# A change to a kernel

A Trainium2 kernel in raw Bass. Each change is traced through the code before it is run; then its result is given, and at the end why.

## The inputs

From the reference program:

~~~python
kernel_name = 'mk_hybrid_d1_jaxref_r8_8e816c'
~~~

The reference program's inputs, by name, type and shape:

~~~text
L0_attn_a_x: float32 [16, 256, 128]
L0_attn_a_Wq: float32 [128, 128]
L0_attn_a_bq: float32 [128]
L0_attn_a_Wk: float32 [128, 128]
L0_attn_a_bk: float32 [128]
L0_attn_a_Wv: float32 [128, 128]
L0_attn_a_bv: float32 [128]
L0_attn_a_Wo: float32 [128, 128]
L0_attn_a_bo: float32 [128]
L0_attn_a_W1: float32 [128, 512]
L0_attn_a_b1: float32 [512]
L0_attn_a_W2: float32 [512, 128]
L0_attn_a_b2: float32 [128]
L0_attn_a_g1: float32 [128]
L0_attn_a_beta1: float32 [128]
L0_attn_a_g2: float32 [128]
L0_attn_a_beta2: float32 [128]
L0_attn_b_Wq: float32 [128, 1024]
L0_attn_b_bq: float32 [1024]
L0_attn_b_Wk: float32 [128, 1024]
L0_attn_b_bk: float32 [1024]
L0_attn_b_Wv: float32 [128, 1024]
L0_attn_b_bv: float32 [1024]
L0_attn_b_Wo: float32 [1024, 128]
L0_attn_b_bo: float32 [128]
L0_ffn_Wqkv: float32 [384, 128]
L0_ffn_bqkv: float32 [384]
L0_ffn_Wo: float32 [128, 128]
L0_ffn_bo: float32 [128]
L0_ffn_g1: float32 [128]
L0_ffn_be1: float32 [128]
L0_ffn_g2: float32 [128]
L0_ffn_be2: float32 [128]
L0_ffn_Wg: float32 [8, 128]
L0_ffn_W1: float32 [8, 128, 512]
L0_ffn_b1: float32 [8, 512]
L0_ffn_W2: float32 [8, 512, 128]
L0_ffn_b2: float32 [8, 128]
~~~

## The kernel

This version passes the check below. Parts that the changes do not touch are left out, as marked.

~~~python
from contextlib import ExitStack
import numpy as np
import concourse.bass as bass
from concourse import mybir
F32 = mybir.dt.float32
I32 = mybir.dt.int32
U32 = mybir.dt.uint32
ALU = mybir.AluOpType
ACT = mybir.ActivationFunctionType
AX = mybir.AxisListType
P = 128
D = 128
S, B = 16, 256
T = S * B
NT = T // P
PAIRS = NT // 2
HA = 16
HM, DM = 4, 32
HB, DB = 16, 64
F = 512
FC = F // P
E = 8
ET = (T + E * (P - 1)) // P
EW = F + F + D
ZS = 9
ROOM = (ET + 2) * P
DROP = 4
PAY = 2 * D + 1
HAT = 0.125
ROW = 1.0 / (D * HAT)
EPS = 1e-5
NOWHERE = 1 << 20
GUARD_RUN = 4
PAYS = 5
K_SEEN = 9
EARLY = (K_SEEN * 2 * P - E * (P - 1)) // P
OTHERS = ET - EARLY
def pipeline(eng, n, depth, unroll, body, first):
    assert first >= depth - 1 and (n - first) % unroll == 0
    def peeled(i):
        body(i, i, lambda k: 0 <= i - k < n, lambda k, slots=unroll: (i - k) // slots)
    for i in range(first):
        peeled(i)
    if n > first:
        with eng.Fori(0, (n - first) // unroll) as j:
            for u in range(first, first + unroll):
                body(j * unroll + u, u, lambda k: True,
                     lambda k, slots=unroll: j * (unroll // slots) + (u - k) // slots)
    for i in range(n, n + depth - 1):
        peeled(i)
def after(eng, sem, count):
    if not (isinstance(count, int) and count <= 0):
        eng.wait_ge(sem, count)
def build(nc, A, out):
    ctx = ExitStack()
    with ctx:
        def sb(name, shape, dt=F32):
            return ctx.enter_context(nc.sbuf_tensor(name, shape, dt))
        def sem(name):
            return ctx.enter_context(nc.semaphore(name))
        bank = [ctx.enter_context(nc.psum_tensor(f"bank{b}", [P, 512], F32)) for b in range(4)]
        wide = ctx.enter_context(nc.psum_tensor("wide", [P, 2048], F32))
        bank += [wide[:, 512 * b:512 * (b + 1)] for b in range(4)]
        x1_dram = nc.dram_tensor("x1_dram", [T, D], F32)
        x2_dram = nc.dram_tensor("x2_dram", [T, D], F32)
        x3_dram = nc.dram_tensor("x3_dram", [T, D], F32)
        sorted_dram = [nc.dram_tensor(f"sorted{n}_dram", [P + E * ROOM, PAY], F32) for n in range(2)]
# ... lines 68 to 110 left out
        ones2 = ones[:, :].unsqueeze(1).to_broadcast([P, 2, P])
        def spin(pe, to, count):
            for _ in range(count):
                nc.tensor.matmul(to[:, 0:2 * P], ones[:, :], ones2, start=True, stop=True)
# ... lines 115 to 173 left out
        HALF = 3 * HB * DB
# ... lines 175 to 193 left out
        ZS_OVER_PAY = {5: 11, 7: 12}
        def zs(k):
            at = PAYS * 2 * PAY + k * PAY if k < 5 else 2 * PAY + (k - 5) * PAY
            return rows_e[:, at:at + PAY]
# ... lines 198 to 205 left out
        def on(engine):
            def add(f):
                programs[engine].append(f)
                return f
            return add
# ... lines 211 to 224 left out
            def select(out_, in_, pattern, base, mult, op, fill):
                return nc.gpsimd.affine_select(out=out_, in_=in_, compare_op=op, fill=fill, base=base,
                                               pattern=pattern, channel_multiplier=mult)
# ... lines 228 to 257 left out
        def row(v):
            return v.rearrange("(a n) -> a n", a=1)
        def column(v):
            return v.rearrange("(n a) -> n a", a=1)
        X_PARTS = ((0, 2), (2, 4), (4, 16), (16, 32))
# ... lines 263 to 276 left out
        def bias_rows(half):
            return f["b1"].rearrange("(h e) n -> h (e n)", h=2)[half:half + 1].to_broadcast([P, E // 2 * F])
# ... lines 279 to 306 left out
        def _(act):
            for dst, src in loads_a:
                act.dma_start(dst, src).then_inc(w_a_in, 16)
# ... lines 310 to 313 left out
        hat_kept = sem("hat_kept")
# ... lines 315 to 318 left out
        def _(dve):
            nc.vector.memset(v_r[:, :, :, P:P + 1], 1.0).then_inc(rows_made, 1)
            dve.wait_ge(w_q_in, 16 * len(loads_q))
            nc.vector.tensor_scalar_add(row_a[0:1, 0:2 * D], row_a[0:1, 0:2 * D], 1.0).then_inc(rows_made, 1)
# ... lines 323 to 337 left out
        HAT_BANK, HAT_BANK_B = (4, 5), (6, 7)
        HATS_FIRST = 10
        def hat(width, lhsT, rhs, bias, dst, **kw):
            return dict(width=width, parts=[(0, width, [(lhsT, rhs)] + ([(spread[:, :], bias)] if bias is not None else []))],
                        dst=dst, **kw)
        hats_a = [hat(3 * D, centre[:, :], wa_raw[:, :], row_a[:, :], wa_qkv[:, :]),
                  hat(F, fold_a[:, :], wa1_raw[:, :], row_a2[:, :], wa1[:, :])]
        N_A = len(hats_a)
        CONST_STEPS = 19
# ... lines 347 to 361 left out
        N_T = N_A + len(hats_f) + len(hats_b)
# ... lines 363 to 370 left out
        N_F = N_A + len(hats_f)
        N_HATS = N_F + len(hats_b)
        def hat_bank(n):
            if N_A <= n < N_A + HATS_FIRST:
                return bank[1 + n % 3]
            if N_A <= n < N_F:
                return bank[1 + n % 2]
            return bank[(HAT_BANK if n < N_A else HAT_BANK_B)[n % 2]]
        def hat_products(pe, jobs, first):
            for n, job in enumerate(jobs, first):
                to = hat_bank(n)
                back = 2 if N_A + 2 <= n < N_A + HATS_FIRST else 1
                after(pe, hat_kept, max(n - back, job.get("after", 0)))
                for at, lhsT, eye in job.get("turns", []):
                    last = nc.tensor.transpose(to[:, at:at + lhsT.shape[0]], lhsT, eye)
                for at, w, factors in job.get("parts", []):
                    for m, (lhsT, rhs) in enumerate(factors):
                        last = nc.tensor.matmul(to[:, at:at + w], lhsT, rhs, start=(m == 0), stop=(m == len(factors) - 1))
                last.then_inc(hat_done, 1)
        def with_bias(job):
            return "rows" in job or "cols" in job
        def hat_copies(eng, jobs, first, of_vector=False):
            for n, job in enumerate(jobs, first):
                if with_bias(job) != of_vector:
                    continue
                eng.wait_ge(hat_done, n + 1)
                after(eng, hat_kept, n)
                src = hat_bank(n)[:, 0:job["width"]]
                dst = job["dst"]
                def shaped(x):
                    return x.rearrange("p (n d) -> p n d", n=dst.shape[1]) if len(dst.shape) == 3 else x
                if "rows" in job:
                    copy = nc.vector.scalar_tensor_tensor(out=dst, in0=shaped(job["rows"]), scalar=ROW, in1=shaped(src),
                                                          op0=ALU.mult, op1=ALU.add)
                elif "cols" in job:
                    copy = nc.vector.tensor_tensor(dst, shaped(src), job["cols"].unsqueeze(2).to_broadcast([P, 4, P]),
                                                   ALU.add)
                else:
                    copy = nc.scalar.activation(dst, shaped(src), ACT.Copy, scale=job.get("scale", 1.0))
                copy.then_inc(hat_kept, 1)
        @on("tensor")
        def _(pe):
            pe.wait_ge(const_step, 2)
            spin(pe, bank[7], 5)
            pe.wait_ge(eyes_made, 1)
            pe.wait_ge(w_q_in, 16 * len(loads_q))
            pe.wait_ge(rows_made, 2)
            hat_products(pe, hats_a[:1], 0)
        @on("scalar")
        def _(act):
            hat_copies(act, hats_a[:1], 0)
        def tile(x, n):
            return x[:, bass.ds(n, 1), :].rearrange("p a d -> p (a d)")
        def both(x, n):
            return x[:, bass.ds(n * 2, 2), :]
        def bn(sources, slot, at, done):
            for n, x in enumerate(sources):
                last = nc.vector.bn_stats(stats[:, slot, at + n, :], x)
            last.then_inc(done, 1)
# ... lines 430 to 434 left out
        AT, KS = bank[6][:, 256:512], bank[7][:, 256:256 + P + 1]
        WH = wide[:, 0:1024]
        NDW = P + HA
        A_LAST = PAIRS - 1
        def first_of_two(p, after_next=False):
            return 2 * p + 1
        def second_of_two(p):
            return 2 * p + 2
        GUARDS_AT = (4, 5)
        def write_guard(act, n):
            to = sorted_dram[n][0:E * ROOM, :].rearrange("(e r) d -> e r d", r=ROOM)[:, 0:P, :]
            finite = A["L0_attn_a_x"].rearrange("s b d -> (s b d)")[0:E * P * PAY].rearrange("(e r d) -> e r d", e=E, r=P)
            act.dma_start(to.rearrange("e (a r) d -> e a (r d)", r=GUARD_RUN),
                          finite.rearrange("e (a r) d -> e a (r d)", r=GUARD_RUN)).then_inc(guarded, 16)
        @on("tensor")
        def _(pe):
            g = a_s
            pe.wait_ge(hat_kept, 1)
            def body(i, s, has, lap):
                if has(1):
# ... lines 455 to 462 left out
                if has(7):
                    p = i - 7
                    if p == 0:
                        pe.wait_ge(hat_kept, N_A)
                    pe.wait_ge(g["z1"], p + 1)
                    pe.wait_ge(g["zt"], min(i, PAIRS))
# ... lines 469 to 643 left out
            def aggregate(sem_, p, at, c, made):
                dve.wait_ge(g[sem_], first_of_two(p))
                for t in range(2):
                    last = nc.vector.bn_aggr(mvs[:, c, at + t, :], stats[:, p % 3, at + t, :])
                last.then_inc(g[sem_], 1)
# ... lines 649 to 752 left out
            def times_row(dst, src, row_, op):
                return nc.gpsimd.tensor_tensor(dst, src, row_[:, :].unsqueeze(1).to_broadcast([P, 2, D]), op)
# ... lines 755 to 799 left out
        def _(sp):
            g = a_s
            rows = x1_dram[:, :].rearrange("(h p s) d -> p h s d", p=P, s=S)
            def body(i, s, has, lap):
                sp.wait_ge(g["xo"], second_of_two(i))
                sp.dma_start(rows[:, :, i:i + 1, :].rearrange("p h a d -> p h (a d)"),
                             xout[:, i % 3, :, :]).then_inc(a_stored[i % 3], 16)
            pipeline(sp, PAIRS, 1, 1, body, PAIRS)
        HATS_LATE = {PAIRS + 1: (10, 12), PAIRS + 2: (12, 14), PAIRS + 3: (14, 16), PAIRS + 4: (16, 17)}
        assert len(hats_f) == HATS_LATE[PAIRS + 4][1]
        @on("scalar")
        def _(act):
            act.wait_ge(w_o_in, 16 * len(loads_o))
            act.wait_ge(a_s["w2"], PAIRS)
            act.dma_start(bias_b1[1], bias_rows(1)).then_inc(w_o_in, 16)
        @on("vector")
        def _(dve):
            hat_copies(dve, hats_f[7:HATS_FIRST], N_A + 7, of_vector=True)
        def hats_between(n, i):
            lo, hi = HATS_LATE[i] if n == 0 and i in HATS_LATE else (0, 0)
            return hats_f[lo:hi], N_A + lo
        G_PARTS = ((0, 2), (2, 12), (12, 22), (22, 32))
# ... lines 822 to 830 left out
        LAST = (PAIRS - 1) % 3
        M_BODIES = PAIRS + 9
        PAY_X_BY_DVE, MEANS_BY_DVE = PAIRS - 4, PAIRS - 5
        def clear_p(dve, hats):
            dve.wait_ge(hat_kept, hats)
            nc.vector.memset(p_t[:, :, :, :], 0.0).then_inc(p_cleared, 1)
        def clear_k(pool, sem_, count):
            pool.wait_ge(sem_, count)
            nc.gpsimd.memset(k_x[:, :, :, :], 0.0).then_inc(k_cleared, 1)
        r_step, tabled = (sem("r_" + k) for k in ("step", "tabled"))
        LIST_1, LIST_2 = 10, 17
        ROUND = 3.0 * 2 ** 29
        assert P == 128
        REPEAT = 16
        assert ET - NT < REPEAT <= NT - EARLY
        def full_counts(dve, n, counts):
            nc.vector.scalar_tensor_tensor(out=full[:, :], in0=counts, scalar=-(P - 1) / 2, in1=rooms[:, :], op0=ALU.add,
                                           op1=ALU.subtract).then_inc(r_step, 1)
        def early_list(dve, n, part):
# ... lines 850 to 880 left out
            elif part == 8:
                dve.wait_ge(r_step, made + 9)
                nc.vector.tensor_copy(first_row[:, 0:EARLY], first_f[:, 0:EARLY]).then_inc(tabled, 1)
                nc.vector.tensor_reduce(out=owner_f[:, 0:EARLY], in_=passed_1[:, :, 1:], axis=AX.X, op=ALU.add).then_inc(r_step, 1)
            elif part == 9:
                dve.wait_ge(r_step, made + 10)
                nc.vector.tensor_copy(owner[:, 0:EARLY], owner_f[:, 0:EARLY]).then_inc(tabled, 1)
                nc.vector.memset(owner[:, ET:], 0)
                nc.vector.memset(drop[:, 0:DROP + EARLY], 0.0)
        def other_list(dve, n, part):
            made = n * (LIST_1 + LIST_2) + LIST_1
            over_e = tile_of[:, :].unsqueeze(2).to_broadcast([P, OTHERS, E])
            def over_j(x):
                return x.unsqueeze(1).to_broadcast([P, OTHERS, E])
            if part == 0:
                dve.wait_ge(totals, n + 1)
                nc.vector.tensor_tensor(n_tiles[:, :], bank[6][:, 0:E], rooms_up[:, :], ALU.subtract).then_inc(r_step, 1)
                nc.vector.tensor_scalar_add(room_last[:, :], bank[6][:, 0:E], float(-P))
                nc.vector.memset(passed[:, :, 0:1], 1.0)
                dve.wait_ge(r_step, made + 1)
                nc.vector.tensor_scalar_add(n_tiles[:, :], n_tiles[:, :], ROUND).then_inc(r_step, 1)
            elif part == 1:
                dve.wait_ge(r_step, made + 2)
                nc.vector.tensor_scalar_add(n_tiles[:, :], n_tiles[:, :], -ROUND).then_inc(r_step, 1)
                dve.wait_ge(r_step, made + 3)
                nc.vector.tensor_tensor(ends_m[:, :, :], upto[:, :, :], n_tiles[:, :].unsqueeze(1).to_broadcast([P, E, E]),
                                        ALU.mult).then_inc(r_step, 1)
                nc.vector.tensor_tensor(tile_off[:, :], rooms[:, :], n_tiles[:, :], ALU.add)
            elif part == 2:
                dve.wait_ge(r_step, made + 4)
                nc.vector.tensor_reduce(out=ends[:, :], in_=ends_m[:, :, :], axis=AX.X, op=ALU.add).then_inc(r_step, 1)
                dve.wait_ge(r_step, made + 5)
                nc.vector.tensor_tensor(ends[:, :], ends[:, :], cut[:, :], ALU.subtract).then_inc(r_step, 1)
            elif part == 3:
                dve.wait_ge(r_step, made + 6)
                nc.vector.tensor_scalar(beyond[:, :], tile_no[:, 0:OTHERS], ends[:, E - 1:E], float(-REPEAT * P), ALU.is_ge,
                                        ALU.mult).then_inc(r_step, 1)
                nc.vector.tensor_tensor(tile_off[:, :], tile_off[:, :], ends[:, :], ALU.subtract)
                dve.wait_ge(r_step, made + 7)
                nc.vector.tensor_tensor(tile_of[:, :], tile_no[:, 0:OTHERS], beyond[:, :], ALU.add).then_inc(r_step, 1)
            elif part == 4:
                dve.wait_ge(r_step, made + 8)
                nc.vector.tensor_tensor(passed[:, :, 1:], over_e, over_j(ends[:, :]), ALU.is_ge)
                nc.vector.tensor_tensor(rows_m[:, :, :], over_e, over_j(tile_off[:, :]), ALU.add).then_inc(r_step, 1)
            elif part == 5:
                dve.wait_ge(r_step, made + 9)
                nc.vector.tensor_tensor(rows_c[:, :, :], rows_m[:, :, :], over_j(room_last[:, :]), ALU.min).then_inc(r_step, 1)
                dve.wait_ge(r_step, made + 10)
                nc.vector.tensor_tensor(rows_c[:, :, :], rows_c[:, :, :], passed[:, :, 0:E], ALU.mult).then_inc(r_step, 1)
            elif part == 6:
                dve.wait_ge(r_step, made + 11)
                nc.vector.tensor_reduce(out=first_f[:, EARLY:], in_=rows_c[:, :, :], axis=AX.X, op=ALU.max).then_inc(r_step, 1)
                nc.vector.tensor_reduce(out=owner_f[:, EARLY:], in_=passed[:, :, 1:], axis=AX.X, op=ALU.add).then_inc(r_step, 1)
            elif part == 7:
                dve.wait_ge(r_step, made + 13)
                nc.vector.tensor_copy(first_row[:, EARLY:], first_f[:, EARLY:]).then_inc(tabled, 1)
                nc.vector.tensor_copy(owner[:, EARLY:ET], owner_f[:, EARLY:]).then_inc(tabled, 1)
            elif part == 8:
                dve.wait_ge(tabled, n * 4 + 4)
                nc.vector.tensor_tensor(rows_m[:, :, :], rows_m[:, :, :], passed[:, :, 0:E], ALU.mult).then_inc(r_step, 1)
                dve.wait_ge(r_step, made + 14)
                nc.vector.tensor_reduce(out=owner_f[:, EARLY:], in_=rows_m[:, :, :], axis=AX.X, op=ALU.max).then_inc(r_step, 1)
            elif part == 9:
                dve.wait_ge(r_step, made + 15)
                nc.vector.tensor_tensor(owner_f[:, EARLY:], owner_f[:, EARLY:], first_f[:, EARLY:], ALU.subtract).then_inc(r_step, 1)
                dve.wait_ge(r_step, made + 16)
                nc.vector.tensor_scalar(drop[:, DROP + EARLY:], owner_f[:, EARLY:], at_row[:, 0:1], float(NOWHERE), ALU.is_gt,
                                        ALU.mult).then_inc(r_step, 1)
# ... lines 949 to 953 left out
        def times(k, slots, n):
            return 16 * n * len(range(k, ET, slots))
        TB, HA_, HB_ = bank[0], bank[1], bank[2]
        VB = [bank[3], bank[4], bank[5]]
        AHEAD, ACT_RELU = 3, 9
        def turn_tile(pe, n, k):
            pe.wait_ge(loaded[k], times(k, ZS, n) + 16)
            nc.tensor.transpose(VB[k][:, 256:256 + P], zs(k)[:, 0:D], ident[:, :]).then_inc(e_s["turned"], 1)
        def hidden_tile(pe, n, k):
            g, o = e_s, n * ET
            pe.wait_ge(g["zt"], o + k + 1)
            pe.wait_ge(g["w1"], n + o + k + 1)
            after(pe, g["relu_a"], o + k)
            after(pe, g["relu_b"], o + k)
            for m in range(FC):
                to = HA_ if m < 2 else HB_
                last = nc.tensor.matmul(to[:, (m % 2) * P:(m % 2 + 1) * P], we_t[:, k, m * P:(m + 1) * P],
                                        zt[:, k, 0, 0:P], start=True, stop=True)
                if m == 1:
                    last.then_inc(g["hid_a"], 1)
            last.then_inc(g["hid_b"], 1)
        def output_tile(pe, n, k):
            g, o = e_s, n * ET
            pe.wait_ge(g["relu_a"], o + k + 1)
            pe.wait_ge(g["relu_b"], o + k + 1)
            pe.wait_ge(g["w2"], o + k + 1)
            for m in range(FC):
                nc.tensor.matmul(VB[k][:, 0:P], hid_e[:, k, m, :], we_t[:, k, F + m * P:F + (m + 1) * P],
                                 start=(m == 0), stop=False)
            nc.tensor.matmul(VB[k][:, 0:P], zt[:, k, 0, 0:P], we_t[:, k, 2 * F:], start=False, stop=True).then_inc(g["v"], 1)
        def first_matrix(act, n, i, c):
            e = act.value_load(owner[0:1, bass.ds(i, 1)], min_val=0, max_val=E - 1)
            nc.scalar.activation(we_t[:, c, 0:F], we[:, bass.ds(e, 1), 0:F].rearrange("p a n -> p (a n)"),
                                 ACT.Copy).then_inc(e_s["w1"], 1)
        def rows_turned(act, n, k):
            act.wait_ge(e_s["turned"], n * ET + k + 1)
            nc.scalar.activation(zt[:, k, 0, 0:P], VB[k][:, 256:256 + P], ACT.Copy, bias=HAT).then_inc(e_s["zt"], 1)
        def relu_half(act, n, k, half):
            src, first = (HA_, 0) if half == "a" else (HB_, 2)
            act.wait_ge(e_s["hid_" + half], n * ET + k + 1)
            nc.scalar.activation(hid_e[:, k % 3, first:first + 2, :], src[:, 0:256].rearrange("p (m t) -> p m t", m=2),
                                 ACT.Relu).then_inc(e_s["relu_" + half], 1)
        def second_matrix(dve, n, k):
            e = dve.value_load(owner[0:1, bass.ds(k, 1)], min_val=0, max_val=E - 1)
            nc.vector.tensor_copy(we_t[:, k, F:], we[:, bass.ds(e, 1), F:].rearrange("p a n -> p (a n)")).then_inc(e_s["w2"], 1)
        def attention_block(n, src_dram, stored_before):
            o, ob, os_, oa = n * PAIRS, n * M_BODIES, n * (MEANS_BY_DVE + 9), n * (2 * PAIRS - MEANS_BY_DVE)
            TT, QV, KB, SB, WO, AV, GB, RB = (bank[k] for k in range(8))
            def uses(pair, slots, each):
                return each * (n * len(range(pair % slots, PAIRS, slots)) + pair // slots + 1)
# ... lines 1004 to 1011 left out
                def body(i, s, has, lap):
                    c = i % 3
                    if i == 0:
                        sp.wait_ge(p_cleared, n + 1)
                    sp.wait_ge(g["p_c"], o + i + 1)
                    after(sp, g["att"], o + i - 2)
                    for q in range(4):
                        rows_q = slice(32 * q, 32 * q + 32)
                        sp.dma_start(p_t[rows_q, c, q, :, :], p_c[rows_q, c, :].rearrange("p (g k) -> p g k", k=32))\
                            .then_inc(p_in[c], 16)
                pipeline(sp, PAIRS, 1, 1, body, PAIRS)
            @on("tensor")
            def _(pe):
                g = m_s
                def body(i, s, has, lap):
                    if has(1):
                        p = i - 1
                        if i == 1:
                            spin(pe, WO, 1)
                        pe.wait_ge(g["zt0"], o + p + 1)
                        after(pe, g["q"], o + p)
                        after(pe, g["v"], o + p)
                        nc.tensor.matmul(QV[:, 0:256], wf_qkv[:, 0:D], zt_m[:, p % 6, :], start=True, stop=True)
                        for t in range(2):
                            last = nc.tensor.matmul(QV[:, 256 + t * P:256 + (t + 1) * P], zt_m[:, p % 6, t * P:(t + 1) * P],
                                                    wf_qkv[:, 2 * D:], start=True, stop=True)
                        last.then_inc(g["qv"], 1)
                    if has(0):
                        pe.wait_ge(g["z0"], o + i + 1)
                        after(pe, g["zt0"], o + i)
                        after(pe, g["zt1"], o + i - 6)
                        for t in range(2):
                            last = nc.tensor.transpose(TT[:, t * P:(t + 1) * P], z1[:, i % 3, t, :], ident[:, :])
                        last.then_inc(g["turned0"], 1)
                    if has(8):
                        p, c = i - 8, (i - 8) % 3
                        if i == PAIRS + 7:
                            hidden_tile(pe, n, 1)
                            output_tile(pe, n, 0)
                        pe.wait_ge(g["hot"], o + p + 1)
                        after(pe, g["placed"], o + p)
                        if p == K_SEEN:
                            nc.tensor.matmul(RB[:, 2 * E:3 * E], ones[:, :], gone[:, c, 0, :], start=True, stop=True)
                        nc.tensor.matmul(RB[:, 0:2 * E], lower[:, :], hot[:, c, :, :].rearrange("p t e -> p (t e)"),
                                         start=True, stop=False)
                        nc.tensor.matmul(RB[:, 0:2 * E], ones[:, :], gone[:, c, :, :].rearrange("p t e -> p (t e)"),
                                         start=False, stop=True).then_inc(g["rank"], 1)
                    if has(7):
                        p = i - 7
                        if i == PAIRS + 6:
                            turn_tile(pe, n, 2)
                        pe.wait_ge(g["zt1"], o + p + 1)
                        after(pe, g["gate_read"], o + p)
                        for t in range(2):
                            last = nc.tensor.matmul(GB[:, t * E:(t + 1) * E], zg_t[:, p % 3, t * P:(t + 1) * P], wg[:, :],
                                                    start=True, stop=True)
                        last.then_inc(g["gate"], 1)
                    if n == 0 and i == PAIRS + 1:
                        pe.wait_ge(g["v"], o + PAIRS)
                    hat_products(pe, *hats_between(n, i))
# ... lines 1072 to 1080 left out
                    if has(1):
# ... lines 1082 to 1084 left out
                        pe.wait_ge(g["kd"], o + p + 1)
                        after(pe, g["own"], 2 * (o + p))
                        for t in range(2):
                            for q in range(4):
                                at = t * P + 32 * q
                                last = nc.tensor.matmul(SB[32 * q:32 * q + 32, t * P:(t + 1) * P], q_s[:, c, at:at + 32],
                                                        k_x[:, c, :, at:at + 32], start=True, stop=True)
                        last.then_inc(g["s"], 1)
                    if has(0):
                        pe.wait_ge(g["zt0"], o + i + 1)
                        after(pe, g["k"], o + i)
                        after(pe, g["kd"], o + i)
                        nc.tensor.matmul(KB[:, 0:256], wf_qkv[:, D:2 * D], zt_m[:, i % 6, :], start=True,
                                         stop=True).then_inc(g["kk"], 1)
                    if has(6):
                        p = i - 6
                        if i == PAIRS + 5:
                            pe.wait_ge(g["wo_kept"], o + PAIRS)
                            turn_tile(pe, n, 0)
                            turn_tile(pe, n, 1)
                            hidden_tile(pe, n, 0)
                        elif i > PAIRS and n:
                            spin(pe, KB, 2)
                        pe.wait_ge(g["z1"], o + p + 1)
                        pe.wait_ge(g["zt0"], o + min(i + 1, PAIRS))
                        after(pe, g["zt1"], o + p)
                        for t in range(2):
                            last = nc.tensor.transpose(TT[:, 256 + t * P:256 + (t + 1) * P], pay[:, p % PAYS, t, 0:D], ident[:, :])
                        last.then_inc(g["turned1"], 1)
                    if has(4):
                        p, c = i - 4, (i - 4) % 3
                        pe.wait_ge(p_in[c], uses(p, 3, 64))
                        pe.wait_ge(g["v"], o + p + 1)
                        after(pe, g["att_t"], o + p)
                        for t in range(2):
                            for h in range(HM):
                                last = nc.tensor.matmul(AV[DM * h:DM * (h + 1), t * P:(t + 1) * P],
                                                        v_m[:, p % 6, t, DM * h:DM * (h + 1)], p_t[:, c, :, t * HM + h, :],
                                                        start=True, stop=True)
                        last.then_inc(g["att"], 1)
                if n == 0:
                    pe.wait_ge(hat_kept, N_A + HATS_FIRST)
                    pe.wait_ge(a_s["r2"], PAIRS)
                    spin(pe, WO, 4)
                else:
                    spin(pe, WO, 10)
                    pe.wait_ge(x_back[0], 16 * (2 * n + 2))
                    spin(pe, WO, 5)
                pipeline(pe, PAIRS, 9, 1, body, PAIRS)
                nc.tensor.matmul(GB[:, 0:E], ones[:, :], gone[:, LAST, 1, :], start=True, stop=False)
                nc.tensor.matmul(GB[:, 0:E], ones[:, :], hot[:, LAST, 1, :], start=False, stop=True).then_inc(totals, 1)
            @on("scalar")
            def _(act):
                g = m_s
                def body(i, s, has, lap):
# ... lines 1140 to 1190 left out
                    if has(1):
# ... lines 1192 to 1196 left out
                        for h in range(2):
                            rows_h = slice(DM * h, DM * (h + 1))
                            last = nc.scalar.activation(k_x[rows_h, c, h, :], KB[rows_h, 0:256], ACT.Copy)
                        last.then_inc(g["k"], 1)
                    hat_copies(act, *hats_between(n, i - 1))
                    if i == PAIRS + 5:
                        act.wait_ge(tabled, n * 4 + 2)
                        if n == 0:
                            act.wait_ge(hat_kept, N_F)
                        first_matrix(act, n, 0, 0)
                        rows_turned(act, n, 0)
# ... lines 1208 to 1217 left out
                if n == 0:
                    act.wait_ge(hat_kept, N_A + 4)
                    nc.scalar.activation(p_t[:, :, :, :].rearrange("p a q g k -> p (a q g k)"),
                                         zero[:, 0:1].to_broadcast([P, 3 * P * 2 * HM]), ACT.Copy).then_inc(p_cleared, 1)
                pipeline(act, PAIRS, 8, 1, body, PAIRS)
            @on("vector")
            def _(dve):
                g = m_s
                def body(i, s, has, lap):
                    scores = SB[:, 0:2 * HM * 32].rearrange("p (g two k) -> p g two k", two=2, k=16)
                    logits = GB[:, 0:2 * E].rearrange("p (t e) -> p t e", t=2)
                    weight = rank_w[:, :].unsqueeze(1).to_broadcast([P, 2, E])
                    if has(13):
                        p = i - 13
                        dve.wait_ge(g["best"], 2 * (o + p) + 2)
                        nc.vector.tensor_tensor(hot[:, p % 3, :, :], weight, best[:, :].unsqueeze(2).to_broadcast([P, 2, E]),
                                                ALU.is_equal).then_inc(g["gone0"], 1)
                    if has(8):
                        c = (i - 8) % 3
                        dve.wait_ge(g["sum"], 3 * (o + i - 8) + 2)
                        nc.vector.tensor_tensor(inv2[:, c, :, :], inv[:, c, :].unsqueeze(2).to_broadcast([P, 2 * HM, 2]),
                                                pmask[:, :].unsqueeze(1).to_broadcast([P, 2 * HM, 2]),
                                                ALU.mult).then_inc(g["sum"], 1)
                    if has(13):
                        p, c = i - 13, (i - 13) % 3
                        dve.wait_ge(g["gone0"], o + p + 1)
                        nc.vector.tensor_tensor(gone[:, c, 1, :], gone[:, c, 0, :], hot[:, c, 0, :],
                                                ALU.add).then_inc(g["hot"], 1)
                    if n == 0 and i == PAIRS + 7:
                        dve.wait_ge(w_o_in, 16 * (len(loads_o) + 1))
                    hat_copies(dve, *hats_between(n, i - 6), of_vector=True)
                    if has(11):
                        p = i - 11
                        dve.wait_ge(g["wo_kept"], o + p + 1)
                        bn([tmp[:, p % 3, 0, :], tmp[:, p % 3, 1, :]], p % 3, 2, g["stats1"])
                    if has(7):
                        p = i - 7
                        dve.wait_ge(g["s"], o + p + 1)
                        nc.vector.tensor_scalar_mul(s16[:, p % 3, :, :], scores[:, :, 0, :], pmask[:, 0:1]).then_inc(g["own"], 1)
                    if has(8):
                        p, c = i - 8, (i - 8) % 3
                        dve.wait_ge(g["sum"], 3 * (o + p) + 3)
                        nc.vector.tensor_tensor(p_x[:, c, :, :, :],
                                                s16[:, c, :, :].unsqueeze(2).to_broadcast([P, 2 * HM, 2, 16]),
                                                inv2[:, c, :, :].unsqueeze(3).to_broadcast([P, 2 * HM, 2, 16]),
                                                ALU.mult).then_inc(g["prob"], 1)
                    if has(7):
                        p, c = i - 7, (i - 7) % 3
                        dve.wait_ge(g["own"], 2 * (o + p) + 1)
                        nc.vector.scalar_tensor_tensor(out=s16[:, c, :, :], in0=scores[:, :, 1, :], scalar=pmask[:, 1:2],
                                                       in1=s16[:, c, :, :], op0=ALU.mult, op1=ALU.add).then_inc(g["own"], 1)
                    if has(11):
# ... lines 1270 to 1277 left out
                        if p < MEANS_BY_DVE:
                            last.then_inc(g["agg1"], 1)
                        else:
                            last.then_inc(g["agg0"], 1)
                            dve.wait_ge(g["agg0"], oa + PAIRS + p - MEANS_BY_DVE + 1)
# ... lines 1283 to 1296 left out
                    if has(6):
# ... lines 1298 to 1301 left out
                        after(dve, g["s"], o + p - 2)
                        nc.vector.tensor_tensor(k_x[2 * DM:, c, 2:4, :], KB[2 * DM:, 0:256].unsqueeze(1).to_broadcast([2 * DM, 2, 256]),
                                                k_mask[2 * DM:, :].unsqueeze(2).to_broadcast([2 * DM, 2, 256]),
                                                ALU.mult).then_inc(g["kd"], 1)
                    if has(13):
                        p = i - 13
                        if p == K_SEEN + 1:
                            early_list(dve, n, 3)
                            early_list(dve, n, 4)
                        elif p == K_SEEN + 2:
                            early_list(dve, n, 7)
                            early_list(dve, n, 8)
# ... lines 1314 to 1329 left out
                    if i == 13 + K_SEEN:
                        early_list(dve, n, 1)
                        early_list(dve, n, 2)
                    elif i == 14 + K_SEEN:
                        early_list(dve, n, 5)
                        early_list(dve, n, 6)
                    elif i == 15 + K_SEEN:
                        early_list(dve, n, 9)
                    if has(12):
# ... lines 1339 to 1362 left out
                    if has(11):
                        p = i - 11
                        nc.vector.tensor_copy(pay[:, p % PAYS, :, 2 * D:].rearrange("p t a -> p (t a)").bitcast(U32),
                                              token[:, p * 2:(p + 1) * 2])
                        if p >= PAY_X_BY_DVE:
                            nc.vector.tensor_tensor(pay[:, p % PAYS, :, D:2 * D], both(xa, p),
                                                    b2f[:, :].unsqueeze(1).to_broadcast([P, 2, D]), ALU.add).then_inc(g["pay_x"], 1)
                    if has(7):
                        p, c = i - 7, (i - 7) % 3
                        dve.wait_ge(g["sum"], 3 * (o + p) + 1)
                        nc.vector.reciprocal(inv[:, c, :], sums[:, c, :]).then_inc(g["sum"], 1)
                    if has(0):
                        for k, (lo, _) in enumerate(G_PARTS):
                            if 2 * i == lo:
                                dve.wait_ge(x_back[k], 16 * (2 * n + 2))
                            elif 2 * i < lo < 2 * i + 2:
                                dve.wait_ge(x_back[k], 16 * (2 * n + 2))
                        bn([tile(xa, i * 2), tile(xa, i * 2 + 1)], i % 3, 0, g["stats0"])
                    if i == PAIRS + 11:
                        dve.wait_ge(tabled, n * 4 + 2)
                        if n == 0:
                            dve.wait_ge(hat_kept, N_F)
                        second_matrix(dve, n, 0)
                        second_matrix(dve, n, 1)
                    if i == PAIRS + 12:
                        second_matrix(dve, n, 2)
                if n > 0:
                    dve.wait_ge(totals, n)
                else:
                    dve.wait_ge(tokens_made, 1)
                nc.vector.memset(hot[:, 2, 1, :], 0.0).then_inc(cleared, 1)
                nc.vector.tensor_copy(gone[:, 2, 1, :], rooms_row[:, :]).then_inc(cleared, 1)
                dve.wait_ge(cleared, 2 * n + 2)
                pipeline(dve, PAIRS, 14, 1, body, PAIRS)
            @on("gpsimd")
            def _(pool):
                g = m_s
                def body(i, s, has, lap):
                    if has(0) or has(9):
                        w, c = slice(0 if has(0) else 2, 4 if has(9) else 2), i % 3
                        if has(0):
                            pool.wait_ge(g["agg0"], oa + i + 1)
                            after(pool, g["z0"], o + i - 2)
                        if has(9):
# ... lines 1407 to 1414 left out
                        nc.gpsimd.tensor_tensor(shift[:, c, w], nmean[:, c, w], rstd[:, c, w], ALU.mult).then_inc(g["shift"], 1)
                    if has(8) and i - 8 < PAY_X_BY_DVE:
                        p = i - 8
                        if p >= PAYS:
# ... lines 1419 to 1432 left out
        def experts(n, target):
            o = n * ET
            def scattered(pair):
                return 32 * (n * len(range(pair % PAYS, PAIRS, PAYS)) + pair // PAYS + 1)
            DEPTH, FIRST = 5, 12
            ACT_FIRST = 12
            assert EARLY < FIRST
            @on("gpsimd")
            def _(pool):
                g = e_s
                def body(i, s, has, lap):
                    if has(4) and not isinstance(i, int):
                        pool.wait_ge(g["dest"], o + i - 3)
                        pool.wait_ge(g["y"], o + i - 3)
# ... lines 1447 to 1460 left out
            def _(sp):
                g = e_s
                sp.wait_ge(tabled, n * 4 + 1)
                for p in range(K_SEEN - PAYS, K_SEEN):
                    sp.wait_ge(sorted_[p % PAYS], scattered(p))
                sp.wait_ge(guarded, 16 * 2)
                def body(i, s, has, lap):
                    if isinstance(i, int) and i in ZS_OVER_PAY:
                        sp.wait_ge(sorted_[ZS_OVER_PAY[i] % PAYS], scattered(ZS_OVER_PAY[i]))
                    if isinstance(i, int) and i < ZS:
# ... lines 1471 to 1474 left out
                    if isinstance(i, int) and i == EARLY:
                        sp.wait_ge(tabled, n * 4 + 3)
                        for p in range(PAIRS - PAYS, PAIRS):
                            sp.wait_ge(sorted_[p % PAYS], scattered(p))
# ... lines 1479 to 1482 left out
            def _(pe):
                g = e_s
                def body(i, s, has, lap):
# ... lines 1486 to 1506 left out
                    if has(2):
# ... lines 1508 to 1511 left out
                        for m in range(FC):
                            nc.tensor.matmul(VB[c2][:, 0:P], hid_e[:, c2, m, :], we_t[:, c2, F + m * P:F + (m + 1) * P],
                                             start=(m == 0), stop=False)
                        nc.tensor.matmul(VB[c2][:, 0:P], zt[:, c2, 0, 0:P], we_t[:, c2, 2 * F:], start=False,
                                         stop=True).then_inc(g["v"], 1)
                pipeline(pe, ET, 3, ZS, body, FIRST)
            @on("scalar")
            def _(act):
                g = e_s
                def body(i, s, has, lap):
                    c, c1 = s % 3, (s - 1) % 3
                    if isinstance(i, int) and i < AHEAD:
                        return
                    if has(0):
                        act.wait_ge(g["turned"], o + i + 1)
                        nc.scalar.activation(zt[:, c, 0, 0:P], TB[:, 0:P], ACT.Copy, bias=HAT).then_inc(g["zt"], 1)
                    if has(1):
                        act.wait_ge(g["hid_a"], o + i)
                        nc.scalar.activation(hid_e[:, c1, 0:2, :], HA_[:, 0:256].rearrange("p (m t) -> p m t", m=2),
                                             ACT.Relu).then_inc(g["relu_a"], 1)
                    if isinstance(i, int) and AHEAD <= i <= ACT_RELU:
                        relu_half(act, n, i - 1, "b")
                    if has(0):
                        after(act, g["hid_b"], o + i - 1)
                        if isinstance(i, int) and i + 1 == EARLY:
                            act.wait_ge(tabled, n * 4 + 4)
                        first_matrix(act, n, i + 1, (s + 1) % 3)
                pipeline(act, ET, 2, 3, body, ACT_FIRST)
            @on("vector")
            def _(dve):
                g = e_s
                def body(i, s, has, lap):
                    c, c1 = s % 3, (s - 1) % 3
                    if isinstance(i, int) and i < AHEAD:
                        return
                    if isinstance(i, int) and i == EARLY:
                        dve.wait_ge(tabled, n * 4 + 4)
                    if has(0):
                        e = dve.value_load(owner[0:1, bass.ds(i, 1)], min_val=0, max_val=E - 1)
                    if has(3):
                        dve.wait_ge(g["v"], o + i - 2)
                        nc.vector.bn_stats(stats[:, c, 0, :], VB[c][:, 0:P]).then_inc(g["stats"], 1)
                        dve.wait_ge(g["stats"], o + i - 2)
                    if has(1) and not (isinstance(i, int) and i <= ACT_RELU):
                        dve.wait_ge(g["hid_b"], o + i)
                        nc.vector.tensor_scalar_max(hid_e[:, c1, 2:4, :], HB_[:, 0:256].rearrange("p (m t) -> p m t", m=2),
# ... lines 1558 to 1560 left out
                    if has(4):
                        nc.vector.scalar_tensor_tensor(out=tmp[:, c1, 0, :], in0=VB[c1][:, 0:P], scalar=mv[:, c1, 0:1],
                                                       in1=g2f[:, :], op0=ALU.subtract, op1=ALU.mult).then_inc(g["tmp"], 1)
                    if has(3):
                        dve.wait_ge(g["agg"], o + i - 2)
                        nc.vector.tensor_scalar_add(var_e[:, c, :], mv[:, c, 1:2], EPS).then_inc(g["var"], 1)
                    if has(4):
                        dve.wait_ge(g["tmp"], o + i - 3)
                        if has(7):
                            dve.wait_ge(stored[(s - 7) % 3], lap(7, 3) * 16 + (times((s - 7) % 3, 3, n) + 16))
                        row = zs((s - 4) % ZS)
                        nc.vector.tensor_tensor(dest[:, c1, :], row[:, 2 * D:].bitcast(U32), drop[:, bass.ds(i, 1)], ALU.add).then_inc(g["dest"], 1)
                        dve.wait_ge(g["rstd"], o + i - 3)
                        nc.vector.scalar_tensor_tensor(out=xout[:, c1, 0, :], in0=tmp[:, c1, 0, :],
                                                       scalar=rstd[:, c1, 0:1], in1=row[:, D:2 * D], op0=ALU.mult,
                                                       op1=ALU.add).then_inc(g["y"], 1)
                    if has(0):
                        after(dve, g["v"], o + i - 2)
                        nc.vector.tensor_copy(we_t[:, c, F:], we[:, bass.ds(e, 1), F:].rearrange("p a n -> p (a n)"))\
                            .then_inc(g["w2"], 1)
                    if isinstance(i, int):
                        if i < AHEAD + 5:
                            other_list(dve, n, 2 * (i - AHEAD))
                            other_list(dve, n, 2 * (i - AHEAD) + 1)
                pipeline(dve, ET, 5, ZS, body, FIRST)
        def block_b():
            b_s = {k: sem("b_" + k) for k in (
                "stats0", "agg", "step", "rstd", "shift", "z", "turned", "zt", "gram", "gram_kept", "xw", "xw_kept", "fac", "fac_kept",
                "bo", "m", "m_kept",
                "out", "x3")}
            b_stored = a_stored
            def stored_to(k, count):
                return count + 16 * len(range(k, PAIRS, 3))
            DEPTH, FIRST = 4, 7
            TB, MB, OB = bank[0], bank[1], bank[2]
            XW, FAC = wide[:, 0:1024], wide[:, 1024:2048]
            G_COLS = slice(256, 384)
            @on("sync")
            def _(sp):
                for k in range(3):
                    sp.wait_ge(stored[k], times(k, 3, 1))
                rows = x2_dram[:, :].rearrange("(t p) d -> p t d", p=P)
# ... lines 1603 to 1605 left out
                def body(i, s, has, lap):
                    if has(3):
                        sp.wait_ge(b_s["x3"], i - 2)
                        sp.dma_start(x3_rows[:, :, bass.ds(i - 3, 1), :].rearrange("p h a d -> p h (a d)"),
                                     xout[:, s % 3, :, :]).then_inc(b_stored[s % 3], 16)
                pipeline(sp, PAIRS, DEPTH, 3, body, FIRST)
            @on("gpsimd")
            def _(pool):
                g = b_s
                def body(i, s, has, lap):
                    c = s % 3
                    pool.wait_ge(g["agg"], i + 1)
                    after(pool, g["z"], i - 2)
                    nc.gpsimd.tensor_tensor(var_m[:, c, 0:2], mvs[:, c, 0:2, 1], eps4[:, 0:2], ALU.add)
                    nc.gpsimd.tensor_tensor(nmean[:, c, 0:2], mvs[:, c, 0:2, 0], minus4[:, 0:2], ALU.mult).then_inc(g["step"], 1)
                    pool.wait_ge(g["step"], i * 2 + 1)
                    nc.gpsimd.tensor_tensor(rstd[:, c, 0:2], var_m[:, c, 0:2], half_neg[:, 0:2], ALU.pow).then_inc(g["rstd"], 1)
                    pool.wait_ge(g["rstd"], i + 1)
                    nc.gpsimd.tensor_tensor(shift[:, c, 0:2], nmean[:, c, 0:2], rstd[:, c, 0:2], ALU.mult).then_inc(g["step"], 1)
                    pool.wait_ge(g["step"], i * 2 + 2)
                    nc.gpsimd.tensor_tensor(shift[:, c, 0:2], shift[:, c, 0:2], hats[:, 0, 0:2], ALU.add).then_inc(g["shift"], 1)
                pipeline(pool, PAIRS, 1, 3, body, FIRST)
                clear_k(pool, hat_kept, N_HATS)
            @on("tensor")
            def _(pe):
# ... lines 1631 to 1732 left out
        def _(sp):
            sp.wait_ge(m_s["s"], PAIRS)
            for m, w in enumerate(("Wq", "Wk", "Wv")):
                sp.dma_start(wb_raw[:, m, :], b[w]).then_inc(wb_in, 16)
        experts(0, x2_dram[:, :])
        @on("tensor")
        def _(pe):
            pe.wait_ge(wb_in, 16 * 3)
            hat_products(pe, hats_b[:2], N_F)
            spin(pe, bank[0], 4)
            hat_products(pe, hats_b[2:], N_F + 2)
        @on("scalar")
        def _(act):
            hat_copies(act, hats_b, N_F)
        @on("vector")
        def _(dve):
            hat_copies(dve, hats_b, N_F, of_vector=True)
# ... lines 1750 to 1753 left out
        def _(sp):
            for k in range(3):
                sp.wait_ge(stored[k], times(k, 3, 2))
        block = ctx.enter_context(nc.Block())
        @block.sync
        def _(eng):
            for stage in programs["sync"]:
                stage(eng)
        @block.gpsimd
        def _(eng):
            for stage in programs["gpsimd"]:
                stage(eng)
        @block.scalar
        def _(eng):
            for stage in programs["scalar"]:
                stage(eng)
        @block.vector
        def _(eng):
            for stage in programs["vector"]:
                stage(eng)
        @block.tensor
        def _(eng):
            for stage in programs["tensor"]:
                stage(eng)
def kernel(**inputs):
    import concourse.bacc as bacc
    from concourse.bass_utils import run_bass_kernel_spmd
    nc = bacc.Bacc("TRN2", target_bir_lowering=False, num_devices=1)
    arrays, dram = {}, {}
    for name, value in inputs.items():
        arrays[name] = np.ascontiguousarray(value)
        dram[name] = nc.dram_tensor(name, arrays[name].shape, mybir.dt.from_np(arrays[name].dtype), kind="ExternalInput").ap()
    out = nc.dram_tensor("out", (S, B, D), F32, kind="ExternalOutput").ap()
    build(nc, dram, out)
    result = run_bass_kernel_spmd(nc, [arrays], core_ids=[0])
    return result.results[0]["out"]
~~~

## The check

Each version is built for the chip and then run in the instruction-level simulator with its race detector on. The run must end, and the outputs must be finite and agree with the reference within bounds. A version can fail by a data race, a semaphore race, a deadlock, NaN or inf, wrong values, a read of memory that it has not written, or a refusal by the build. The simulator fills memory that was never written with NaN and refuses most reads of bytes that still belong to an earlier tile.

## Change 1, to the kernel above

~~~diff
--- before.py
+++ after.py
@@ -1047,6 +1047,7 @@
                         p, c = i - 8, (i - 8) % 3
                         if i == PAIRS + 7:
                             hidden_tile(pe, n, 1)
+                            spin(pe, VB[1], 1)
                             output_tile(pe, n, 0)
                         pe.wait_ge(g["hot"], o + p + 1)
                         after(pe, g["placed"], o + p)
@@ -1100,11 +1101,12 @@
                         p = i - 6
                         if i == PAIRS + 5:
                             pe.wait_ge(g["wo_kept"], o + PAIRS)
+                            spin(pe, SB, 1)
                             turn_tile(pe, n, 0)
                             turn_tile(pe, n, 1)
                             hidden_tile(pe, n, 0)
-                        elif i > PAIRS and n:
-                            spin(pe, KB, 2)
+                        elif i > PAIRS and (n or i == PAIRS + 4):
+                            spin(pe, SB if i == PAIRS + 4 else KB, 3 if i == PAIRS + 4 else 2)
                         pe.wait_ge(g["z1"], o + p + 1)
                         pe.wait_ge(g["zt0"], o + min(i + 1, PAIRS))
                         after(pe, g["zt1"], o + p)
@@ -1246,6 +1248,14 @@
                     if n == 0 and i == PAIRS + 7:
                         dve.wait_ge(w_o_in, 16 * (len(loads_o) + 1))
                     hat_copies(dve, *hats_between(n, i - 6), of_vector=True)
+                    if i == PAIRS + 11:
+                        dve.wait_ge(tabled, n * 4 + 2)
+                        if n == 0:
+                            dve.wait_ge(hat_kept, N_F)
+                        second_matrix(dve, n, 0)
+                        second_matrix(dve, n, 1)
+                    if i == PAIRS + 12:
+                        second_matrix(dve, n, 2)
                     if has(11):
                         p = i - 11
                         dve.wait_ge(g["wo_kept"], o + p + 1)
@@ -1378,14 +1388,6 @@
                             elif 2 * i < lo < 2 * i + 2:
                                 dve.wait_ge(x_back[k], 16 * (2 * n + 2))
                         bn([tile(xa, i * 2), tile(xa, i * 2 + 1)], i % 3, 0, g["stats0"])
-                    if i == PAIRS + 11:
-                        dve.wait_ge(tabled, n * 4 + 2)
-                        if n == 0:
-                            dve.wait_ge(hat_kept, N_F)
-                        second_matrix(dve, n, 0)
-                        second_matrix(dve, n, 1)
-                    if i == PAIRS + 12:
-                        second_matrix(dve, n, 2)
                 if n > 0:
                     dve.wait_ge(totals, n)
                 else:
@@ -1579,9 +1581,12 @@
                         nc.vector.tensor_copy(we_t[:, c, F:], we[:, bass.ds(e, 1), F:].rearrange("p a n -> p (a n)"))\
                             .then_inc(g["w2"], 1)
                     if isinstance(i, int):
-                        if i < AHEAD + 5:
-                            other_list(dve, n, 2 * (i - AHEAD))
-                            other_list(dve, n, 2 * (i - AHEAD) + 1)
+                        if i == AHEAD:
+                            other_list(dve, n, 0)
+                            other_list(dve, n, 1)
+                            other_list(dve, n, 2)
+                        elif i < AHEAD + 8:
+                            other_list(dve, n, i - AHEAD + 2)
                 pipeline(dve, ET, 5, ZS, body, FIRST)
         def block_b():
             b_s = {k: sem("b_" + k) for k in (
~~~

### Trace

1. The hunks, in the diff's order, with PAIRS=16, ET=39, EARLY=10, OTHERS=29, K_SEEN=9.
 - Hunk 1: `spin(pe, VB[1], 1)` at tensor i=23, between `hidden_tile(1)` and `output_tile(0)`. It touches bank 4 (WO), columns 0:256.
 - Hunk 2: `spin(pe, SB, 1)` at i=21 after the `wo_kept` wait. At i=20, in both blocks, there are three spins on SB (bank 3). At i=17..19 with n=1 two KB spins remain.
 - Hunks 3 and 4: vector `second_matrix` for tiles 0, 1 (i=27) and 2 (i=28) moves from the body's end to just after `hat_copies`, with its waits on `tabled` and `hat_kept`.
 - Hunk 5: `other_list` parts go from two per trip over i=3..7 to parts 0, 1, 2 at i=3 and one per trip over i=4..10.

2. Operands of the spins. `spin` writes `to[:, 0:2 * P]`, 256 fp32 columns, 1 KiB of a 2 KiB bank, from `ones` and `ones2`. The same call already targets WO and KB. TensorE writes PSUM in fp32, and `VB[1]` is bank[4], a plain PSUM tensor, so operand and memory are legal.

3. Can the i=20 spin on SB meet a reader of scores? The last writer is pair 15 at tensor i=16. The printed readers are the two vector `own` instructions, both at vector i=22 for p=15. The spin has no `own` wait of its own. Tensor has(4) at i=19 handles p=15 and waits `p_in[c]` at `uses(p, 3, 64)`. With c=0 and n=0 that is 64*(15//3+1)=384, every transfer into slot 0.

4. Sync issues those transfers only after `g["p_c"]` reaches o+16. The producer of `p_c` is left out. Its data are the probabilities, which `p_x` receives at vector i=23 after `sum` reaches 3*(o+15)+3. The vector queue is strict FIFO, per the Trainium skill's page on the tensor engine, and the second `own` read (i=22) stands before that write. The reciprocal's `sum` increment also precedes it. So both printed reads of scores precede the full `p_in` count that the tensor queue has already waited for at i=19.

5. Do late hats share bank 3 at i=20? `hat_bank` gives `bank[1 + n % 2]` from N_A+10 on, so banks 1 and 2. The earlier hats that may use bank 3 are covered by `pe.wait_ge(hat_kept, N_A + HATS_FIRST)` before the pipeline. Hat index 2+16=18 lands in bank 1. No hat remains in SB.

6. At i=21 the new SB spin comes before `turn_tile(0)`, which writes VB[0] columns 256:384 in the same bank. Both are TensorE, and matmuls complete in program order. Nothing reads bank 3 between the spins and the turn. The PSUM page's warning is that `start=True` clears written-bits for a whole bank over the quadrants. Bank 3 has no open group here, since each score matmul carried start and stop. The `output_tile(0)` group begins later with start=True, at i=23.

7. The bank 4 spin at i=23: does it disturb tile 1's turned rows? They sit in VB[1] columns 256:384, not in 0:256, but the scalar read of that bank would collide in time. `hidden_tile(1)`, just before, waits `g["zt"]` at o+2, which `rows_turned` for tile 1 increments on completion of its read. WO's attention data were waited for by `wo_kept` at o+16 at i=21. The next writer of VB[1] 0:128 is output tile 1, with start=True. The bank is idle.

8. Written-bits at i=23: the VB[0] group opens after the spin and closes inside `output_tile(0)`. The RB group in bank 7 opens later still. The spin falls inside no group.

9. The moved `second_matrix`. At vector i=27 has(11) is false (p=16); has(12) has p=15 and has(13) p=14. `tabled` n*4+2 comes from `early_list` parts 8 and 9, both at i=24, so it is met before. The owner entries are complete when that count arrives.

10. Can its `hat_kept` N_F wait deadlock? It now precedes the rest of i=27. The vector's `hat_copies` calls stand at i=23..26, the scalar's at scalar i=18..21. The last product is at tensor i=20, which needs hot≥13 (vector i=25) and readings of gate 12 and placement 11, near vector i=24. Scalar i=21 could need tensor i=21, which waits hot≥14 (vector i=26), or at most tensor i=22, which waits hot≥15. That increment is in the first has(13) blocks of vector i=27, before the moved code. Some scalar waits are left out, but no printed line needs the later half of vector i=27.

11. Bytes of `we_t[:, 0..2, F:]`: with n=1 the last readers through `we_t` are tile products of the previous expert stage, and vector has(3) waited `v` up to its last tile, 38, at i=41. With n=0 there is no earlier expert reader. The `w2` increments stay in order 1, 2, 3. What else shares storage with `we_t` is in left-out lines.

12. `other_list` coverage: i=3 runs 0, 1, 2; i=4→3, 5→4, 6→5, 7→6, 8→7, 9→8, 10→9. Each part runs once and in order. Trips 0..2 return early, and the tail's i≥39 satisfies neither branch. Count of `r_step`: parts 0 to 6 give 2, 2, 2, 2, 1, 2, 2 = 13; parts 8 and 9 give 2 each, so 17 = LIST_2. Each `made` wait sees the same increments as before.

13. Is `tabled` n*4+4 late for the vector engine? It waits at the start of i=10; part 7 now runs at the end of i=8. Part 8 at i=9 waits the same count before overwriting `owner_f`. Had part 7 slipped to i=10, this would hang; it does not.

14. Scalar waits the same count at i=9 before `first_matrix` for tile 10. Vector i=8 needs `v`≥o+6, hence tile 5, whose `w1` and relu come by scalar i=6. Sync waits n*4+3 at tile 10; tensor needs that row only at its trip 10. No cycle forms.

15. `drop` is written from column 14 on by part 9 at i=10. The reader uses `drop[:, bass.ds(i, 1)]`, so column 14 is first read at i=14; columns 4..13 come from the `memset` in `early_list`. At i=14 the reader first waits `g["tmp"]` at o+11, incremented by a vector instruction issued after part 9, so FIFO completion covers the write. `owner` entries from 10 are read only after the waits of steps 13 and 14.

16. Forecast: no fault is met on the printed lines. The riskiest new access is the i=20 spin on SB without an `own` wait; `pe.wait_ge(p_in[c], uses(p, 3, 64))` for pair 15 closes it. Remaining doubt is storage sharing and scalar waits in left-out lines. The version should pass.

Verdict before the run: it passes the check (chance of passing: 88 in 100).

### Result

The version passed the check.

## Why change 1 passed

A near version failed with a data race:

~~~text
PsumBankConflict: PSUM bank conflict (core 0): PE WRITE(wide) and the earlier Activation READ(wide) both use PSUM bank 5, partitions 0-31, and nothing orders them: the earlier instruction is Activation instruction #460 and engine PE is only synchronized with Activation instructions through #459.
Prior Instruction I-3779 : ACT Activation wait:S[e_turned]>=3 out=[dt.float32@zt_set+1024:[[1536, 128], [1, 128]]] in=[dt.float32@wide_set+768:[[2048, 128], [1, 128]], 0.125, 1, 0] func=ActivationFunctionType.Copy  update:S[e_zt]++1
[cut]
~~~

From that version to this one:

~~~diff
--- before.py
+++ after.py
@@ -1048,5 +1048,5 @@
                         if i == PAIRS + 7:
                             hidden_tile(pe, n, 1)
-                            spin(pe, VB[2], 1)
+                            spin(pe, VB[1], 1)
                             output_tile(pe, n, 0)
                         pe.wait_ge(g["hot"], o + p + 1)
@@ -1107,5 +1107,5 @@
                             hidden_tile(pe, n, 0)
                         elif i > PAIRS and (n or i == PAIRS + 4):
-                            spin(pe, SB, 3 if i == PAIRS + 4 else 2)
+                            spin(pe, SB if i == PAIRS + 4 else KB, 3 if i == PAIRS + 4 else 2)
                         pe.wait_ge(g["z1"], o + p + 1)
                         pe.wait_ge(g["zt0"], o + min(i + 1, PAIRS))
~~~

The bank-4 spin could break most easily. It stands between `hidden_tile(pe, n, 1)` and `output_tile(pe, n, 0)`, while the scalar engine is still reading turned tiles from columns 256:384 of the VB banks. The rule, from the PSUM page and the message, is that two engines in one bank and quadrant need an order, even on disjoint columns.

`hidden_tile(1)` waits `pe.wait_ge(g["zt"], o + k + 1)`, so zt is at least o+2. `rows_turned` raises zt once per tile on completion, so its read of VB[1] is over. The older WO data were closed at i=21 by `pe.wait_ge(g["wo_kept"], o + PAIRS)`.

The near version spun on VB[2]. The message's read waits `S[e_turned]>=3` and starts at wide+768, which is 512+256, columns 256:384 of bank 5. It is `rows_turned` of tile 2 in the first block. That read makes zt 3, while PE had waited only for 2: synchronized through #459, and the read is #460. Naming VB[1] puts the spin on the bank that the existing wait covers. The other line that differs moves the second block's spins at i=17..19 from SB (bank 3) back to KB (bank 2); neither is the bank of the message.

The other new spins, on SB at i=20 and i=21, come after the `p_in[c]` wait for pair 15 at i=19, which is 384 in the first block. The printed path from `own` reads through `p_x` to the sync transfers leads there, except for the left-out producer of `p_c`.

On a chip. No chip run of this version is shown, and a pass in the simulator leaves that open.

The trace in hindsight. The forecast was right. Step 7 decided it: the zt wait at o+2 covers tile 1's read of the spun bank.

Step 2 is false: "`VB[1]` is bank[4], a plain PSUM tensor". bank[4] is `wide[:, 0:512]`, since only banks 0 to 3 are plain; the conclusion that the operand is legal stands.

Step 4 rests on the left-out producer of `p_c`, step 10 partly on left-out scalar waits, and step 11 on left-out storage lines. The pass settles these for the simulator: no unordered access, hang or reuse of bytes was reported. The recounts of the `p_in` count of 384 (24 transfers of 16 each), 17 `r_step` increments and parts 3 to 9 over i=4..10 hold.

To carry over. When a filler matmul is put into a PSUM bank that another engine reads at other columns, find which tile's read the preceding PE wait covers. A count of two completed reads clears the banks of tiles 0 and 1, not that of tile 2.
